# Blocked token layout for x and adj, with the h1 transpose moved from TensorE to DVE 32×32 transposes plus SBUF-to-SBUF DMAs

A Trainium2 kernel in Tile, reviewed for correctness before it was run.

## The reference

~~~python
import numpy as np
import jax
import jax.numpy as jnp
def _softmax(x, axis=-1):
    return jax.nn.softmax(x, axis=axis)
def _gelu(x):
    return jax.nn.gelu(x, approximate=True)
def _silu(x):
    return jax.nn.silu(x)
def _sigmoid(x):
    return jax.nn.sigmoid(x)
def _layernorm(x, axis=-1, eps=1e-5):
    m = jnp.mean(x, axis=axis, keepdims=True)
    v = jnp.var(x, axis=axis, keepdims=True)
    return (x - m) / jnp.sqrt(v + eps)
def _scatter_add(tgt, idx, src, axis=0):
    return tgt.at[idx].add(src)
def _segment_sum(src, seg, n):
    return jax.ops.segment_sum(src, seg, n)
kernel_name = 'mk_adj_preln_d2_adj_512_3d8471'
def setup_inputs(seed: int = 0):
    np.random.seed(seed)
    _w = jnp.asarray
    def _rec_inputs():
        import jax
        import jax.numpy as jnp
        _gk = jax.random.key(seed)
        x = -0.0003929 + 0.9999 * jax.random.normal(jax.random.fold_in(_gk, 1), (64, 256, 512), jnp.float32)
        _a = jax.random.bernoulli(jax.random.fold_in(_gk, 2), 0.0625, (256, 256))
        _a = jnp.logical_or(_a, jnp.swapaxes(_a, -1, -2))
        _a = jnp.logical_or(_a, jnp.eye(256, dtype=bool))
        _af = _a.astype(jnp.float32)
        _af = _af * jax.random.uniform(jax.random.fold_in(_gk, 3), (256, 256), jnp.float32, 0.05, 1)
        adj = _af
        return x, adj
    x, adj = _rec_inputs()
    def _L0_gnn_setup():
        import jax, jax.numpy as jnp
        import numpy as np
        B, N, D, O = (8, 4096, 512, 512)
        key = jax.random.key(seed)
        k1, k2, k3, k4 = jax.random.split(key, 4)
        x = jax.random.normal(k1, (B, N, D), dtype=jnp.float32)
        adj = jax.random.uniform(k2, (N, N), dtype=jnp.float32)
        weight = jax.random.normal(k3, (D, O), dtype=jnp.float32) * 0.02
        bias = jax.random.normal(k4, (O,), dtype=jnp.float32) * 0.02
        return {'x': x, 'adj': adj, 'weight': weight, 'bias': bias}
    _L0_gnn_all = _L0_gnn_setup()
    _L0_gnn_in = {k: v for k, v in _L0_gnn_all.items() if k in ('weight', 'bias', )}
    del _L0_gnn_all
    def _L1_gnn_setup():
        import jax, jax.numpy as jnp
        import numpy as np
        B, N, D, H = (4, 2048, 512, 8)
        HD = D // H
        key = jax.random.key(seed)
        ks = jax.random.split(key, 10)
        x = jax.random.normal(ks[0], (B, N, D), dtype=jnp.float32)
        adj = (jax.random.uniform(ks[1], (N, N)) < 0.1).astype(jnp.float32)
        s = 1.0 / np.sqrt(D)
        Wq = jax.random.normal(ks[2], (D, D), dtype=jnp.float32) * s
        Wk = jax.random.normal(ks[3], (D, D), dtype=jnp.float32) * s
        Wv = jax.random.normal(ks[4], (D, D), dtype=jnp.float32) * s
        Wo = jax.random.normal(ks[5], (D, D), dtype=jnp.float32) * s
        bq = jnp.zeros((D,), jnp.float32)
        bk = jnp.zeros((D,), jnp.float32)
        bv = jnp.zeros((D,), jnp.float32)
        bo = jnp.zeros((D,), jnp.float32)
        return {'x': x, 'adj': adj, 'Wq': Wq, 'bq': bq, 'Wk': Wk, 'bk': bk, 'Wv': Wv, 'bv': bv, 'Wo': Wo, 'bo': bo}
    _L1_gnn_all = _L1_gnn_setup()
    _L1_gnn_in = {k: v for k, v in _L1_gnn_all.items() if k in ('Wq', 'bq', 'Wk', 'bk', 'Wv', 'bv', 'Wo', 'bo', )}
    del _L1_gnn_all
    return {
        "x": x,
        "adj": adj,
        "L0_gnn_weight": _L0_gnn_in["weight"],
        "L0_gnn_bias": _L0_gnn_in["bias"],
        "L1_gnn_Wq": _L1_gnn_in["Wq"],
        "L1_gnn_bq": _L1_gnn_in["bq"],
        "L1_gnn_Wk": _L1_gnn_in["Wk"],
        "L1_gnn_bk": _L1_gnn_in["bk"],
        "L1_gnn_Wv": _L1_gnn_in["Wv"],
        "L1_gnn_bv": _L1_gnn_in["bv"],
        "L1_gnn_Wo": _L1_gnn_in["Wo"],
        "L1_gnn_bo": _L1_gnn_in["bo"],
    }
def reference(x, adj, L0_gnn_weight, L0_gnn_bias, L1_gnn_Wq, L1_gnn_bq, L1_gnn_Wk, L1_gnn_bk, L1_gnn_Wv, L1_gnn_bv, L1_gnn_Wo, L1_gnn_bo):
    import jax
    import jax.numpy as jnp
    def _L0_gnn_ref(x, adj, weight, bias):
        import jax, jax.numpy as jnp
        import numpy as np
        B, N, D, O = (8, 4096, 512, 512)
        y = jnp.einsum('nm,bmd->bnd', adj, x)
        out = jnp.einsum('bnd,do->bno', y, weight) + bias
        return out
    def _L1_gnn_ref(x, adj, Wq, bq, Wk, bk, Wv, bv, Wo, bo):
        import jax, jax.numpy as jnp
        import numpy as np
        B, N, D, H = (4, 2048, 512, 8)
        HD = D // H
        b, n, d = x.shape
        q = (x @ Wq + bq).reshape(b, n, H, HD)
        k = (x @ Wk + bk).reshape(b, n, H, HD)
        v = (x @ Wv + bv).reshape(b, n, H, HD)
        scores = jnp.einsum('bqhd,bkhd->bhqk', q, k) / jnp.sqrt(jnp.float32(HD))
        scores = scores + (1.0 - adj)[None, None, :, :] * -1000000000.0
        attn = jax.nn.softmax(scores, axis=-1)
        out = jnp.einsum('bhqk,bkhd->bqhd', attn, v).reshape(b, n, d)
        return out @ Wo + bo
    h = jnp.maximum(_layernorm(x, axis=-1), 0.0)
    x = x + _L0_gnn_ref(h, adj, L0_gnn_weight, L0_gnn_bias)
    h = jnp.maximum(_layernorm(x, axis=-1), 0.0)
    x = x + _L1_gnn_ref(h, adj, L1_gnn_Wq, L1_gnn_bq, L1_gnn_Wk, L1_gnn_bk, L1_gnn_Wv, L1_gnn_bv, L1_gnn_Wo, L1_gnn_bo)
    return x
~~~

## The kernel before

This version passed the check below.

~~~python
from contextlib import ExitStack
import concourse.bass as bass
import concourse.tile as tile
from concourse import mybir
from concourse.masks import make_identity
from concourse._compat import with_exitstack
F32 = mybir.dt.float32
I32 = mybir.dt.int32
AF = mybir.ActivationFunctionType
ALU = mybir.AluOpType
AX = mybir.AxisListType
P = 128
EPS = 1e-5
SCALE = 1.0 / 8.0
MASKED = -1000000000.0
BOUND = 1.0e22
def load_weight(nc, pool, w, name):
    t = pool.tile([P, w.shape[0] // P, w.shape[1]], F32, name=name)
    nc.sync.dma_start(t, w.rearrange("(c p) o -> p c o", p=P))
    return t
def load_row(nc, pool, b, name):
    t = pool.tile([P, b.shape[0]], F32, name=name)
    nc.sync.dma_start(t, bass.AP(tensor=b.tensor, offset=b.offset, ap=[[0, P], [1, b.shape[0]]]))
    return t
def load_column(nc, pool, b, name):
    t = pool.tile([P, b.shape[0] // P], F32, name=name)
    nc.sync.dma_start(t, b.rearrange("(c p) -> p c", p=P))
    return t
def moments(nc, pool, mv, t, src, name):
    st = pool.tile([P, nc.vector.BN_STATS_DIM], F32, tag="st", name=f"st_{name}_{t}")
    nc.vector.bn_stats(st, src)
    nc.vector.bn_aggr(mv[:, t, :], st)
def norm_scales(nc, pool, mhalf, mv, name):
    n = mv.shape[1]
    rs = pool.tile([P, n], F32, tag="rs", name=f"rs_{name}")
    nb = pool.tile([P, n], F32, tag="nb", name=f"nb_{name}")
    nc.vector.tensor_scalar(rs, mv[:, :, 1], EPS, None, op0=ALU.add)
    nc.vector.tensor_scalar(nb, mv[:, :, 0], -1.0, None, op0=ALU.mult)
    nc.gpsimd.tensor_tensor(rs, rs, mhalf[:, :n], op=ALU.pow)
    nc.gpsimd.tensor_tensor(nb, nb, rs, op=ALU.mult)
    return rs, nb
def general_path(tc, x, adj, w0, b0, wq, bq, wk, bk, wv, bv, wo, bo, out):
    nc = tc.nc
    B, N, D = x.shape
    H, HD = 8, D // 8
    DC, NT, HP = D // P, N // P, H // 2
    with ExitStack() as ctx:
        const = ctx.enter_context(tc.tile_pool(name="g_const", bufs=1))
        act = ctx.enter_context(tc.tile_pool(name="g_act", bufs=1))
        att = ctx.enter_context(tc.tile_pool(name="g_att", bufs=2))
        small = ctx.enter_context(tc.tile_pool(name="g_small", bufs=2))
        psum = ctx.enter_context(tc.tile_pool(name="g_psum", bufs=1, space=bass.MemoryType.PSUM))
        adj_sb = const.tile([P, NT, N], F32, name="g_adj")
        nc.sync.dma_start(adj_sb, adj.rearrange("(t p) m -> p t m", p=P))
        w0_sb = load_weight(nc, const, w0, "g_w0")
        wq_sb = load_weight(nc, const, wq, "g_wq")
        wk_sb = load_weight(nc, const, wk, "g_wk")
        wv_sb = load_weight(nc, const, wv, "g_wv")
        wo_sb = load_weight(nc, const, wo, "g_wo")
        b0_r = load_row(nc, const, b0, "g_b0")
        bv_r = load_row(nc, const, bv, "g_bv")
        bo_r = load_row(nc, const, bo, "g_bo")
        bq_c = load_column(nc, const, bq, "g_bq")
        bk_c = load_column(nc, const, bk, "g_bk")
        ident = const.tile([P, P], F32, name="g_ident")
        make_identity(nc, ident)
        mhalf = const.tile([P, NT], F32, name="g_mhalf")
        nc.vector.memset(mhalf, -0.5)
        adjT = const.tile([P, NT, N], F32, name="g_adjT")
        pa = psum.tile([P, NT, N], F32, tag="mm", name="g_pa", bufs=2)
        for k in range(NT):
            for t in range(NT):
                nc.tensor.transpose(pa[:, k, t * P:(t + 1) * P], adj_sb[:, t, k * P:(k + 1) * P], ident)
        nc.vector.tensor_copy(adjT, pa)
        mask = const.tile([P, NT, N], F32, name="g_mask")
        nc.vector.tensor_scalar(mask, adj_sb, -1.0, 1.0, op0=ALU.mult, op1=ALU.add)
        nc.vector.tensor_scalar(mask, mask, MASKED, None, op0=ALU.mult)
        mask_b = mask.rearrange("p t m -> p (t m)")[:, None, :].to_broadcast([P, 2, NT * N])
        def body(i):
            xt = act.tile([P, NT, D], F32, name="g_xt")
            nc.sync.dma_start(xt, x[bass.ds(i, 1)].rearrange("b (t p) d -> p (b t) d", p=P))
            mv = small.tile([P, NT, 2], F32, name="g_mv0")
            for t in range(NT):
                moments(nc, small, mv, t, xt[:, t, :], "g0")
            rs, nb = norm_scales(nc, small, mhalf, mv, "g0")
            h = act.tile([P, NT, D], F32, name="g_h")
            for t in range(NT):
                nc.scalar.activation(h[:, t, :], xt[:, t, :], AF.Relu, bias=nb[:, t:t + 1], scale=rs[:, t:t + 1])
            nc.gpsimd.tensor_tensor(xt, xt, b0_r[:, None, :].to_broadcast([P, NT, D]), op=ALU.add)
            yT = act.tile([P, DC, N], F32, name="g_yT")
            for d in range(DC):
                ps = psum.tile([P, N], F32, tag="mm", name=f"g_py{d}", bufs=2)
                for k in range(NT):
                    nc.tensor.matmul(ps, h[:, k, d * P:(d + 1) * P], adjT[:, k, :],
                                     start=(k == 0), stop=(k == NT - 1))
                nc.scalar.copy(yT[:, d, :], ps)
            x1 = act.tile([P, NT, D], F32, name="g_x1")
            mv = small.tile([P, NT, 2], F32, name="g_mv1")
            for t in range(NT):
                ps = psum.tile([P, D], F32, tag="mm", name=f"g_pw{t}", bufs=2)
                for d in range(DC):
                    nc.tensor.matmul(ps, yT[:, d, t * P:(t + 1) * P], w0_sb[:, d, :],
                                     start=(d == 0), stop=(d == DC - 1))
                nc.vector.tensor_tensor(x1[:, t, :], ps, xt[:, t, :], op=ALU.add)
                moments(nc, small, mv, t, x1[:, t, :], "g1")
            rs, nb = norm_scales(nc, small, mhalf, mv, "g1")
            h1T = act.tile([P, DC, N], F32, name="g_h1T")
            for t in range(NT):
                h1 = act.tile([P, D], F32, name="g_h1")
                nc.scalar.activation(h1, x1[:, t, :], AF.Relu, bias=nb[:, t:t + 1], scale=rs[:, t:t + 1])
                ps = psum.tile([P, DC, P], F32, tag="mm", name=f"g_ph{t}", bufs=2)
                for d in range(DC):
                    nc.tensor.transpose(ps[:, d, :], h1[:, d * P:(d + 1) * P], ident)
                nc.vector.tensor_copy(h1T[:, :, t * P:(t + 1) * P], ps)
            nc.gpsimd.tensor_tensor(x1, x1, bo_r[:, None, :].to_broadcast([P, NT, D]), op=ALU.add)
            qk = []
            for w, bias, n in ((wq_sb, bq_c, "q"), (wk_sb, bk_c, "k")):
                o = act.tile([P, HP, N], F32, name=f"g_{n}T")
                for m in range(HP):
                    ps = psum.tile([P, N], F32, tag="mm", name=f"g_p{n}{m}", bufs=2)
                    for d in range(DC):
                        nc.tensor.matmul(ps, w[:, d, m * P:(m + 1) * P], h1T[:, d, :],
                                         start=(d == 0), stop=(d == DC - 1))
                    nc.scalar.activation(o[:, m, :], ps, AF.Identity, bias=bias[:, m:m + 1])
                qk.append(o)
            v = act.tile([P, NT, D], F32, name="g_v")
            for t in range(NT):
                ps = psum.tile([P, D], F32, tag="mm", name=f"g_pv{t}", bufs=2)
                for d in range(DC):
                    nc.tensor.matmul(ps, h1T[:, d, t * P:(t + 1) * P], wv_sb[:, d, :],
                                     start=(d == 0), stop=(d == DC - 1))
                nc.vector.tensor_tensor(v[:, t, :], ps, bv_r, op=ALU.add)
            oT = act.tile([P, HP, N], F32, name="g_oT")
            for hp in range(HP):
                ps = psum.tile([P, 2, NT * N], F32, tag="sc", name=f"g_sc{hp}")
                for t in range(NT):
                    for j in range(2):
                        nc.tensor.matmul(ps[:, j, t * N:(t + 1) * N],
                                         qk[0][j * HD:(j + 1) * HD, hp, t * P:(t + 1) * P],
                                         qk[1][j * HD:(j + 1) * HD, hp, :], start=True, stop=True)
                a = att.tile([P, 2 * NT, N], F32, tag="a", name=f"g_a{hp}")
                nc.vector.scalar_tensor_tensor(a.rearrange("p (j t) m -> p j (t m)", j=2), ps, SCALE, mask_b,
                                               op0=ALU.mult, op1=ALU.add)
                nmax = small.tile([P, 2 * NT], F32, name="g_nmax")
                nc.vector.tensor_reduce(nmax, a, AX.X, ALU.max, negate=True)
                den = small.tile([P, 2 * NT], F32, name="g_den")
                for i4 in range(2 * NT):
                    nc.scalar.activation(a[:, i4, :], a[:, i4, :], AF.Exp, bias=nmax[:, i4:i4 + 1],
                                         accum_out=den[:, i4:i4 + 1])
                rden = small.tile([P, 2 * NT], F32, name="g_rden")
                nc.vector.reciprocal(rden, den)
                for i4 in range(2 * NT):
                    nc.gpsimd.tensor_scalar(a[:, i4, :], a[:, i4, :], rden[:, i4:i4 + 1], None, op0=ALU.mult)
                po = psum.tile([P, N], F32, tag="po", name=f"g_po{hp}")
                aT = att.tile([P, 2, NT, N], F32, tag="aT", name=f"g_aT{hp}")
                for j in range(2):
                    ps = psum.tile([P, NT, N], F32, tag="mm", name=f"g_tr{hp}{j}", bufs=2)
                    for k in range(NT):
                        for t in range(NT):
                            nc.tensor.transpose(ps[:, k, t * P:(t + 1) * P],
                                                a[:, j * NT + t, k * P:(k + 1) * P], ident)
                    nc.scalar.copy(aT[:, j], ps)
                    for k in range(NT):
                        nc.tensor.matmul(po[j * HD:(j + 1) * HD, :], v[:, k, (2 * hp + j) * HD:(2 * hp + j + 1) * HD],
                                         aT[:, j, k, :], start=(k == 0), stop=(k == NT - 1))
                nc.vector.tensor_copy(oT[:, hp, :], po)
            for t in range(NT):
                ps = psum.tile([P, D], F32, tag="mm", name=f"g_pp{t}", bufs=2)
                for c in range(HP):
                    nc.tensor.matmul(ps, oT[:, c, t * P:(t + 1) * P], wo_sb[:, c, :],
                                     start=(c == 0), stop=(c == HP - 1))
                nc.vector.tensor_tensor(x1[:, t, :], ps, x1[:, t, :], op=ALU.add)
            nc.sync.dma_start(out[bass.ds(i, 1)].rearrange("b (t p) d -> p (b t) d", p=P), x1)
        with tc.For_i(0, B, 1) as i:
            body(i)
@with_exitstack
def kernel_body(
    ctx: ExitStack,
    tc: tile.TileContext,
    x: bass.AP,
    adj: bass.AP,
    w0: bass.AP,
    b0: bass.AP,
    wq: bass.AP,
    bq: bass.AP,
    wk: bass.AP,
    bk: bass.AP,
    wv: bass.AP,
    bv: bass.AP,
    wo: bass.AP,
    bo: bass.AP,
    out: bass.AP,
):
    nc = tc.nc
    B, N, D = x.shape
    H, HD = 8, D // 8
    DC = D // P
    NT = N // P
    GB = 2
    T = GB * NT
    GN = GB * N
    NG = B // GB
    HQ = 2
    HF = D // 2
    assert (N, D, HD, GN) == (256, 512, 64, 512)
    keep = ctx.enter_context(tc.tile_pool(name="keep", bufs=1))
    stats = keep.tile([P, 2, NG * HQ], F32, name="stats")
    flag = keep.tile([1, 1], I32, name="flag")
    main = ExitStack()
    const = main.enter_context(tc.tile_pool(name="const", bufs=1))
    xpool = main.enter_context(tc.tile_pool(name="x", bufs=3))
    act = main.enter_context(tc.tile_pool(name="act", bufs=1))
    att = main.enter_context(tc.tile_pool(name="att", bufs=1))
    tmp = main.enter_context(tc.tile_pool(name="tmp", bufs=3))
    small = main.enter_context(tc.tile_pool(name="small", bufs=4))
    psum = main.enter_context(tc.tile_pool(name="psum", bufs=1, space=bass.MemoryType.PSUM))
    main.enter_context(tc.manual_schedule())
    free_banks, bank_of = list(range(8)), {}
    def bank(shape, name):
        i = free_banks.pop(0)
        t = psum.tile(shape, F32, tag=f"bank{i}", name=name)
        bank_of[id(t)] = (i, t)
        return t
    def give(t):
        free_banks.append(bank_of.pop(id(t))[0])
    clock, later = [0], []
    def after(delay, fn, *args):
        later.append((clock[0] + delay, len(later), fn, args))
    def tick():
        clock[0] += 1
        due = sorted(e[:2] for e in later if e[0] <= clock[0])
        run_now = [e for d in due for e in later if e[:2] == d]
        later[:] = [e for e in later if e[0] > clock[0]]
        for _, _, fn, args in run_now:
            fn(*args)
    X, H0, Q, K, V, OT, HO = {}, {}, {}, {}, {}, {}, {}
    def load(g):
        X[g] = xpool.tile([P, T, D], F32, tag="x", name=f"x_{g}")
        src = x[g * GB:(g + 1) * GB].rearrange("b (t p) d -> p (b t) d", p=P)
        for t in range(0, T, 1 if g == 0 else T):
            e = t + (1 if g == 0 else T)
            nc.sync.dma_start(X[g][:, t:e, :], src[:, t:e, :])
    def quarter(xt, i, k):
        return xt[:, k * NT:(k + 1) * NT, i * HF:(i + 1) * HF]
    load(0)
    adj_sb = tmp.tile([P, NT, N], F32, tag="u", name="adj_sb")
    nc.sync.dma_start(adj_sb, adj.rearrange("(t p) m -> p t m", p=P))
    w0_sb = load_weight(nc, const, w0, "w0_sb")
    b0_r = load_row(nc, const, b0, "b0_r")
    wq_sb = load_weight(nc, const, wq, "wq_sb")
    bq_c = load_column(nc, const, bq, "bq_c")
    wk_sb = load_weight(nc, const, wk, "wk_sb")
    bk_c = load_column(nc, const, bk, "bk_c")
    wv_sb = load_weight(nc, const, wv, "wv_sb")
    bv_c = const.tile([P, DC], F32, name="bv_c")
    wo_sb = const.tile([P, DC, D], F32, name="wo_sb")
    wo_v = wo.rearrange("(q h f r) o -> h r q f o", q=HQ, h=4, f=2)
    bv_v = bv.rearrange("(q h f r) -> h r q f", q=HQ, h=4, f=2)
    for h in range(4):
        for q in range(HQ):
            nc.sync.dma_start(wo_sb[32 * h:32 * h + 32, 2 * q:2 * q + 2, :], wo_v[h, :, q])
            nc.sync.dma_start(bv_c[32 * h:32 * h + 32, 2 * q:2 * q + 2], bv_v[h, :, q])
    bo_r = load_row(nc, const, bo, "bo_r")
    ident = const.tile([P, P], F32, name="ident")
    make_identity(nc, ident)
    mhalf = const.tile([P, T], F32, name="mhalf")
    nc.vector.memset(mhalf, -0.5)
    ones = const.tile([P, HD], F32, name="ones")
    nc.vector.memset(ones, 1.0)
    adjT = const.tile([P, NT, N], F32, name="adjT")
    pa = bank([P, NT, N], "pa")
    for k in range(NT):
        for t in range(NT):
            nc.tensor.transpose(pa[:, k, t * P:(t + 1) * P], adj_sb[:, t, k * P:(k + 1) * P], ident)
    nc.vector.tensor_copy(adjT, pa)
    give(pa)
    maskT = const.tile([P, NT, N], F32, name="maskT")
    maskT_f = maskT.rearrange("p k n -> p (k n)")
    top = const.tile([P, N], F32, name="top")
    top_b = top[:, None, :].to_broadcast([P, 2 * NT, N])
    def masks():
        nc.vector.tensor_scalar(maskT, adjT, -1.0, 1.0, op0=ALU.mult, op1=ALU.add)
        nc.vector.tensor_scalar(maskT, maskT, MASKED, None, op0=ALU.mult)
        nc.vector.tensor_scalar(adj_sb, adj_sb, -1.0, 1.0, op0=ALU.mult, op1=ALU.add)
        nc.vector.tensor_scalar(adj_sb, adj_sb, MASKED, None, op0=ALU.mult)
        rowmax = small.tile([P, NT], F32, tag="rowmax", name="rowmax", bufs=1)
        nc.vector.tensor_reduce(rowmax, adj_sb, AX.X, ALU.max)
        spread = tmp.tile([P, NT, P], F32, tag="u", name="spread")
        nc.vector.tensor_copy(spread, rowmax[:, :, None].to_broadcast([P, NT, P]))
        pt = bank([P, N], "pt")
        for t in range(NT):
            nc.tensor.transpose(pt[:, t * P:(t + 1) * P], spread[:, t, :], ident)
        nc.vector.tensor_copy(top, pt)
        give(pt)
    def out_bias():
        bvb = tmp.tile([P, DC, P], F32, tag="u", name="bvb")
        nc.vector.tensor_copy(bvb, bv_c[:, :, None].to_broadcast([P, DC, P]))
        ps = bank([P, D], "pbo")
        for d in range(DC):
            nc.tensor.matmul(ps, bvb[:, d, :], wo_sb[:, d, :], start=(d == 0), stop=(d == DC - 1))
        nc.vector.tensor_tensor(bo_r, ps, bo_r, op=ALU.add)
        give(ps)
    def weight_sums(eng, w, name):
        def part(i, j):
            return w[:, 2 * j:2 * j + 2, i * HF:(i + 1) * HF]
        s = {n: const.tile([P, 2, HF], F32, name=f"{name}_{n}") for n in ("s1", "s2", "s4")}
        eng.tensor_tensor(s["s1"], part(1, 0), part(1, 1), op=ALU.add)
        eng.tensor_tensor(s["s2"], s["s1"], part(0, 0), op=ALU.subtract)
        eng.tensor_tensor(part(1, 0), part(0, 0), part(1, 0), op=ALU.subtract)
        eng.tensor_tensor(s["s4"], part(0, 1), s["s2"], op=ALU.subtract)
        s.update(a11=part(0, 0), a12=part(0, 1), a22=part(1, 1), s3=part(1, 0))
        return s
    class Halves:
        def __init__(self, name, chunks):
            self.chunks = chunks
            self.t = {n: act.tile([P, 2, N], F32, tag="t", name=f"{n}_{name}", bufs=8)
                      for n in ("t1", "t2", "t3", "t4")}
        def b(self, j, k, c):
            return self.chunks[2 * j + c][:, k * N:(k + 1) * N]
        def operand(self, n, c):
            return self.b(int(n[1]) - 1, int(n[2]) - 1, c) if n[0] == "b" else self.t[n][:, c, :]
        def sums(self, eng, c, which=("t1", "t2", "t3", "t4")):
            args = {"t1": ("b12", "b11"), "t2": ("b22", "t1"), "t3": ("b22", "b12"), "t4": ("b21", "t2")}
            for n in which:
                p, q = args[n]
                eng.tensor_tensor(self.t[n][:, c, :], self.operand(p, c), self.operand(q, c), op=ALU.subtract)
    def product(ps, s, a, halves, b, by_token, start=True, stop=True):
        for m in range(2):
            for c in range(2):
                w, y = s[a][:, c, :], halves.operand(b, c)
                lhs, rhs = (y, w) if by_token else (w, y)
                nc.tensor.matmul(ps[:, m, :], lhs[:, m * P:(m + 1) * P], rhs, start=(start and m + c == 0), stop=(c == 1),
                                 skip_group_check=True)
    def project(s, halves, by_token, name, read, finish, first_half_first=False):
        def new(n):
            return bank([P, 2, N], f"{name}{n}")
        pa = new("a")
        product(pa, s, "a11", halves, "b11", by_token, stop=False)
        u1 = read(pa, 1)
        yield
        if first_half_first:
            pc = new("c")
            product(pc, s, "s1", halves, "t1", by_token, stop=False)
            yield
        pb = new("b")
        product(pb, s, "a12", halves, "b21", by_token)
        finish(pb, u1, 0, 0)
        give(pb)
        yield
        product(pa, s, "s2", halves, "t2", by_token, start=False, stop=False)
        u2 = read(pa, 2)
        yield
        if not first_half_first:
            pc = new("c")
            product(pc, s, "s1", halves, "t1", by_token, stop=False)
            yield
        product(pa, s, "s3", halves, "t3", by_token, start=False)
        u3 = read(pa, 3)
        finish(pc, u3, 1, 1)
        read(pa, 4)
        give(pa)
        yield
        pd = new("d")
        product(pd, s, "a22", halves, "t4", by_token)
        finish(pd, u3, 1, 0)
        give(pd)
        yield
        product(pc, s, "s4", halves, "b22", by_token, start=False)
        finish(pc, u2, 0, 1)
        give(pc)
        yield
    def partial(name, n):
        return tmp.tile([P, 2, N], F32, tag="u", name=f"u{n}_{name}")
    def add(o, ps, u):
        nc.vector.tensor_tensor(o, ps, u, op=ALU.add)
    RESIDUAL = {1: (0, 0), 2: (0, 1), 3: (1, 1), 4: (1, 0)}
    def ready(g, start):
        xt = X[g]
        mv = small.tile([P, T, 2], F32, tag="mv", name=f"mv0_{g}")
        h = {}
        def scales():
            h["rs"], h["nb"] = norm_scales(nc, small, mhalf, mv, f"0_{g}")
            H0[g] = act.tile([P, T, D], F32, tag="h", name=f"h_{g}")
        def relu(t):
            nc.scalar.activation(H0[g][:, t, :], xt[:, t, :], AF.Relu,
                                 bias=h["nb"][:, t:t + 1], scale=h["rs"][:, t:t + 1])
            nc.gpsimd.tensor_tensor(xt[:, t, :], xt[:, t, :], b0_r, op=ALU.add)
        for t in range(T):
            after(start + t, moments, nc, small, mv, t, xt[:, t, :], f"0_{g}")
        after(start + T, scales)
        for t in range(T):
            after(start + T + 3 + t, relu, t)
    H1, H1T = {}, {}
    def layer0(g):
        xt, h = X[g], H0.pop(g)
        yT = act.tile([P, DC, GN], F32, tag="bT", name=f"yT_{g}")
        halves = Halves(f"y_{g}", [yT[:, d, :] for d in range(DC)])
        for d in (0, 2, 1, 3):
            ps = bank([P, GN], f"py_{g}_{d}")
            for b in range(GB):
                for k in range(NT):
                    nc.tensor.matmul(ps[:, b * N:(b + 1) * N], h[:, b * NT + k, d * P:(d + 1) * P],
                                     adjT[:, k, :], start=(k == 0), stop=(k == NT - 1))
            nc.scalar.copy(yT[:, d, :], ps)
            give(ps)
            if d >= 2:
                halves.sums(nc.gpsimd, d - 2, ("t1", "t2"))
            if d == 3:
                for c in range(2):
                    halves.sums(nc.gpsimd, c, ("t3", "t4"))
            yield
        mv = small.tile([P, T, 2], F32, tag="mv", name=f"mv1_{g}")
        st = [small.tile([P, 2, nc.vector.BN_STATS_DIM], F32, tag="st1", name=f"st1_{g}_{t}", bufs=8) for t in range(T)]
        h1 = H1[g] = act.tile([P, T, D], F32, tag="h", name=f"h1_{g}")
        done = []
        def read(ps, n):
            o = quarter(xt, *RESIDUAL[n])
            add(o, ps, o)
        def finish(ps, u, i, k):
            o = quarter(xt, i, k)
            add(o, ps, o)
            for t in range(NT):
                nc.vector.bn_stats(st[k * NT + t][:, i, :], o[:, t, :])
            done.append(k)
            if done.count(k) == 2:
                s = slice(k * NT, (k + 1) * NT)
                for t in range(k * NT, (k + 1) * NT):
                    nc.vector.bn_aggr(mv[:, t, :], st[t])
                rs, nb = norm_scales(nc, small, mhalf, mv[:, s, :], f"1_{g}_{k}")
                for t in range(NT):
                    nc.scalar.activation(h1[:, k * NT + t, :], xt[:, k * NT + t, :], AF.Relu,
                                         bias=nb[:, t:t + 1], scale=rs[:, t:t + 1])
        yield from project(W0, halves, True, f"w_{g}", read, finish)
    def queries_keys(g):
        xt, h1 = X[g], H1.pop(g)
        h1T = act.tile([P, DC, GN], F32, tag="bT", name=f"h1T_{g}")
        halves = H1T[g] = Halves(f"h_{g}", [h1T[:, d, :] for d in range(DC)])
        for t in range(T):
            ps = bank([P, DC, P], f"ph_{g}_{t}")
            for d in range(DC):
                nc.tensor.transpose(ps[:, d, :], h1[:, t, d * P:(d + 1) * P], ident)
            if t % 2:
                nc.vector.tensor_copy(h1T[:, :, t * P:(t + 1) * P], ps)
            else:
                nc.scalar.copy(h1T[:, :, t * P:(t + 1) * P], ps)
            give(ps)
        for c in range(2):
            halves.sums(nc.gpsimd, c, ("t1", "t2"))
        for c in range(2):
            halves.sums(nc.gpsimd, c, ("t3", "t4"))
        yield
        def out_bias_add(t):
            nc.gpsimd.tensor_tensor(xt[:, t, :], xt[:, t, :], bo_r, op=ALU.add)
        for s, bias, store, n in ((WQ, bq_c, Q, "q"), (WK, bk_c, K, "k")):
            store[g] = {}
            def read(ps, m):
                if m == 4:
                    return
                u = partial(f"{n}_{g}", m)
                for c in range(2):
                    f = 2 * (m == 3) + c
                    nc.scalar.activation(u[:, c, :], ps[:, c, :], AF.Identity, bias=bias[:, f:f + 1])
                return u
            def finish(ps, u, i, k):
                o = store[g][i, k] = act.tile([P, 2, N], F32, tag=f"{n}{i}{k}", name=f"{n}_{g}_{i}{k}")
                add(o, ps, u)
            if n == "k":
                for t in range(T):
                    after(2 * t + 1, out_bias_add, t)
            yield from project(s, halves, False, f"{n}_{g}", read, finish)
    def values(g):
        halves = H1T.pop(g)
        V[g] = {}
        def read(ps, m):
            if m == 4:
                return
            u = partial(f"v_{g}", m)
            nc.scalar.copy(u, ps)
            return u
        def finish(ps, u, i, k):
            o = V[g][i, k] = act.tile([P, NT, HF], F32, tag=f"v{i}{k}", name=f"v_{g}_{i}{k}")
            add(o, ps, u)
        yield from project(WV, halves, True, f"v_{g}", read, finish)
    def post(g):
        xt = X.pop(g)
        halves = HO.pop(g)
        done = []
        def read(ps, n):
            o = quarter(xt, *RESIDUAL[n])
            add(o, ps, o)
        def finish(ps, u, i, k):
            o = quarter(xt, i, k)
            add(o, ps, o)
            done.append(k)
            if done.count(k) == 2:
                nc.sync.dma_start(out[g * GB + k].rearrange("(t p) d -> p t d", p=P), xt[:, k * NT:(k + 1) * NT, :])
        yield from project(WO, halves, True, f"o_{g}", read, finish, first_half_first=g == NG - 1)
    A, AS = {}, {}
    def score(g, qd):
        for c in range(2):
            for b in range(GB):
                ps = [bank([P, NT * N], f"sc_{g}_{qd}_{c}{b}_{j}") for j in range(2)]
                q, k = Q[g][qd, b], K[g][qd, b]
                for kt in range(NT):
                    for j in range(2):
                        nc.tensor.matmul(ps[j][:, kt * N:(kt + 1) * N],
                                         k[j * HD:(j + 1) * HD, c, kt * P:(kt + 1) * P],
                                         q[j * HD:(j + 1) * HD, c, :], start=True, stop=True)
                a = A[c, b] = att.tile([P, 2 * NT, N], F32, tag=f"a{c}{b}", name=f"a_{g}_{qd}_{c}{b}")
                for j in range(2):
                    nc.vector.scalar_tensor_tensor(a[:, j * NT:(j + 1) * NT, :].rearrange("p k n -> p (k n)"),
                                                   ps[j], SCALE, maskT_f, op0=ALU.mult, op1=ALU.add)
                    give(ps[j])
                nc.gpsimd.tensor_tensor(a, a, top_b, op=ALU.subtract)
                after(3 + 2 * c + b, exponent, a)
                after(5 + 2 * c + b, key_sum, g, qd, c, b)
    def exponent(a):
        nc.scalar.activation(a, a, AF.Exp)
    def key_sum(g, qd, c, b):
        s = AS[c, b] = att.tile([P, 2, N], F32, tag=f"as{c}{b}", name=f"as_{g}_{qd}_{c}{b}")
        a4 = A[c, b].rearrange("p (j k) n -> p j k n", j=2)
        nc.gpsimd.tensor_tensor(s, a4[:, :, 0, :], a4[:, :, 1, :], op=ALU.add)
    def attend(g, qd):
        po = [bank([P, GN], f"pav_{g}_{qd}_{f}") for f in range(2)]
        pd = bank([P, GN], f"pden_{g}_{qd}")
        for b in range(GB):
            v = V[g][qd, b]
            for k in range(NT):
                for f in range(2):
                    for h in range(4):
                        nc.tensor.matmul(po[f][h * 32:(h + 1) * 32, b * N:(b + 1) * N],
                                         v[:, k, h * HD + f * 32:h * HD + f * 32 + 32],
                                         A[h // 2, b][:, (h % 2) * NT + k, :],
                                         start=(k == 0), stop=(k == NT - 1), tile_position=(0, h * 32))
        for b in range(GB):
            for h in range(4):
                nc.tensor.matmul(pd[h * 32:(h + 1) * 32, b * N:(b + 1) * N], ones[:, 0:32], AS[h // 2, b][:, h % 2, :],
                                 start=True, stop=True, tile_position=(0, h * 32))
        i = g * HQ + qd
        den = tmp.tile([P, GN], F32, tag="den", name=f"den_{g}_{qd}", bufs=1)
        rden = tmp.tile([P, GN], F32, tag="rden", name=f"rden_{g}_{qd}", bufs=1)
        o = [act.tile([P, GN], F32, tag="oT", name=f"oT_{g}_{qd}_{f}", bufs=6) for f in range(2)]
        chunks = OT.setdefault(g, [])
        chunks += o
        nc.scalar.activation(den, pd, AF.Identity, accum_out=stats[:, 0, i:i + 1])
        give(pd)
        def invert(c):
            nc.vector.reciprocal(rden[:, c * P:(c + 1) * P], den[:, c * P:(c + 1) * P])
        def divide():
            for f in range(2):
                nc.vector.tensor_tensor(o[f], po[f], rden, op=ALU.mult)
                give(po[f])
            nc.scalar.activation(den, rden, AF.Identity, accum_out=stats[:, 1, i:i + 1])
            if qd == (0 if g == NG - 1 else 1):
                HO[g] = Halves(f"o_{g}", chunks)
                for c in range(2):
                    HO[g].sums(nc.gpsimd, c, ("t1",))
            if qd == 1:
                for which in ("t2",), ("t3", "t4"):
                    for c in range(2):
                        HO[g].sums(nc.gpsimd, c, which)
        for c in range(4):
            after(1 + c, invert, c)
        after(5, divide)
    def run(gen, steps=99):
        for _ in zip(range(steps), gen):
            tick()
    ready(0, 0)
    load(1)
    for _ in range(T + 1):
        tick()
    W0 = weight_sums(nc.gpsimd, w0_sb, "w0")
    for _ in range(T + 2):
        tick()
    first = layer0(0)
    run(first, 1)
    masks()
    run(first, 3)
    WQ = weight_sums(nc.gpsimd, wq_sb, "wq")
    run(first)
    first = queries_keys(0)
    run(first, 1)
    WK = weight_sums(nc.gpsimd, wk_sb, "wk")
    run(first, 5)
    WV = weight_sums(nc.gpsimd, wv_sb, "wv")
    out_bias()
    ready(1, 0)
    run(first)
    WO = weight_sums(nc.gpsimd, wo_sb, "wo")
    score(0, 0)
    run(values(0))
    run(layer0(1))
    for g in range(NG):
        attend(g, 0)
        score(g, 1)
        tick()
        if g > 0:
            run(post(g - 1))
        if g + 2 < NG:
            load(g + 2)
            ready(g + 2, 6)
        if g + 1 < NG:
            run(queries_keys(g + 1))
        for _ in range(8 if g == 0 or g + 1 == NG else 0):
            tick()
        attend(g, 1)
        if g + 1 < NG:
            score(g + 1, 0)
        tick()
        if g + 1 < NG:
            run(values(g + 1))
        if g + 2 < NG:
            run(layer0(g + 2))
    while later:
        tick()
    bad = tmp.tile([P, 2 * NG * HQ], F32, tag="u", name="bad")
    worst = small.tile([P, 1], F32, tag="worst", name="worst", bufs=1)
    nc.vector.tensor_scalar(bad, stats.rearrange("p s i -> p (s i)"), BOUND, None, op0=ALU.is_gt)
    nc.vector.tensor_reduce(worst, bad, AX.X, ALU.max)
    last = post(NG - 1)
    run(last, 4)
    pf = bank([1, 1], "pf")
    nc.tensor.matmul(pf, worst, ones[:, 0:1], start=True, stop=True)
    nc.vector.tensor_copy(flag, pf)
    give(pf)
    run(last)
    main.close()
    again = nc.values_load(flag[0:1, 0:1], min_val=0, max_val=P)
    with tc.If(again > 0):
        general_path(tc, x, adj, w0, b0, wq, bq, wk, bk, wv, bv, wo, bo, out)
_INS = ['x', 'adj', 'L0_gnn_weight', 'L0_gnn_bias', 'L1_gnn_Wq', 'L1_gnn_bq', 'L1_gnn_Wk', 'L1_gnn_bk',
        'L1_gnn_Wv', 'L1_gnn_bv', 'L1_gnn_Wo', 'L1_gnn_bo']
_OUTS = [((64, 256, 512), 'float32')]
def kernel(**inputs):
    import numpy as _np
    import concourse.bacc as _bacc
    import concourse.tile as _tile
    from concourse import mybir as _mybir
    from concourse.bass_utils import run_bass_kernel_spmd as _run
    nc = _bacc.Bacc("TRN2", target_bir_lowering=False, num_devices=1)
    arrays, args = {}, []
    for name in _INS:
        a = _np.ascontiguousarray(inputs[name])
        arrays[f"in_{name}_dram"] = a
        args.append(nc.dram_tensor(f"in_{name}_dram", a.shape, _mybir.dt.from_np(a.dtype), kind="ExternalInput").ap())
    for i, (shape, dtype) in enumerate(_OUTS):
        dt = _mybir.dt.from_np(_np.dtype(dtype))
        args.append(nc.dram_tensor(f"out_{i}_dram", shape, dt, kind="ExternalOutput").ap())
    with _tile.TileContext(nc) as tc:
        kernel_body(tc, *args)
    r = _run(nc, [arrays], core_ids=[0])
    got = tuple(r.results[0][f"out_{i}_dram"] for i in range(len(_OUTS)))
    return got[0]
~~~

## The change

The change takes the h1 transposes off TensorE and PSUM. Tokens are loaded in a blocked order, so that a DVE 32×32 block transpose followed by sixteen SBUF-to-SBUF DMAs per graph gives `h1T` in natural token order. `adjT` is built in the same blocked order on both axes, the mask stays natural, and `divide` permutes the attention output back to the blocked order so that it meets the residual. The space for the `r` tiles comes from halving the `t` slots, with the output-side sums moved to `out_sums` so that one set of `t1`..`t4` is live at a time.

~~~diff
--- before.py
+++ after.py
@@ -233,17 +233,23 @@
         later[:] = [e for e in later if e[0] > clock[0]]
         for _, _, fn, args in run_now:
             fn(*args)
     X, H0, Q, K, V, OT, HO = {}, {}, {}, {}, {}, {}, {}
+    NI = P // 32
+    def by_block(dram, i):
+        return dram.rearrange("k (i t b) d -> i b k t d", i=NI, t=NT)[i]
     def load(g):
         X[g] = xpool.tile([P, T, D], F32, tag="x", name=f"x_{g}")
-        src = x[g * GB:(g + 1) * GB].rearrange("b (t p) d -> p (b t) d", p=P)
-        for t in range(0, T, 1 if g == 0 else T):
-            e = t + (1 if g == 0 else T)
-            nc.sync.dma_start(X[g][:, t:e, :], src[:, t:e, :])
+        src = x[g * GB:(g + 1) * GB]
+        for k in range(GB):
+            for i in range(NI):
+                nc.sync.dma_start(X[g][32 * i:32 * i + 32, k * NT:(k + 1) * NT, :], by_block(src, i)[:, k])
     def quarter(xt, i, k):
         return xt[:, k * NT:(k + 1) * NT, i * HF:(i + 1) * HF]
     load(0)
+    adj_r = tmp.tile([P, NT, N], F32, tag="u", name="adj_r")
+    for i in range(NI):
+        nc.sync.dma_start(adj_r[32 * i:32 * i + 32], by_block(adj[None], i)[:, 0])
     adj_sb = tmp.tile([P, NT, N], F32, tag="u", name="adj_sb")
     nc.sync.dma_start(adj_sb, adj.rearrange("(t p) m -> p t m", p=P))
     w0_sb = load_weight(nc, const, w0, "w0_sb")
     b0_r = load_row(nc, const, b0, "b0_r")
@@ -267,20 +273,30 @@
     nc.vector.memset(mhalf, -0.5)
     ones = const.tile([P, HD], F32, name="ones")
     nc.vector.memset(ones, 1.0)
     adjT = const.tile([P, NT, N], F32, name="adjT")
+    adj_p = tmp.tile([P, NT, N], F32, tag="u", name="adj_p")
+    for u in range(NT):
+        nc.vector.tensor_copy(adj_p[:, u, :].rearrange("p (t i b) -> p i t b", i=NI, t=NT),
+                              adj_r[:, u, :].rearrange("p (i t b) -> p i t b", i=NI, t=NT))
     pa = bank([P, NT, N], "pa")
-    for k in range(NT):
-        for t in range(NT):
-            nc.tensor.transpose(pa[:, k, t * P:(t + 1) * P], adj_sb[:, t, k * P:(k + 1) * P], ident)
+    for t in range(NT):
+        for u in range(NT):
+            nc.tensor.transpose(pa[:, t, u * P:(u + 1) * P],
+                                adj_p[:, u, t * P:(t + 1) * P], ident)
     nc.vector.tensor_copy(adjT, pa)
     give(pa)
     maskT = const.tile([P, NT, N], F32, name="maskT")
     maskT_f = maskT.rearrange("p k n -> p (k n)")
     top = const.tile([P, N], F32, name="top")
     top_b = top[:, None, :].to_broadcast([P, 2 * NT, N])
     def masks():
-        nc.vector.tensor_scalar(maskT, adjT, -1.0, 1.0, op0=ALU.mult, op1=ALU.add)
+        pm = bank([P, NT, N], "pm")
+        for k in range(NT):
+            for t in range(NT):
+                nc.tensor.transpose(pm[:, k, t * P:(t + 1) * P], adj_sb[:, t, k * P:(k + 1) * P], ident)
+        nc.vector.tensor_scalar(maskT, pm, -1.0, 1.0, op0=ALU.mult, op1=ALU.add)
+        give(pm)
         nc.vector.tensor_scalar(maskT, maskT, MASKED, None, op0=ALU.mult)
         nc.vector.tensor_scalar(adj_sb, adj_sb, -1.0, 1.0, op0=ALU.mult, op1=ALU.add)
         nc.vector.tensor_scalar(adj_sb, adj_sb, MASKED, None, op0=ALU.mult)
         rowmax = small.tile([P, NT], F32, tag="rowmax", name="rowmax", bufs=1)
@@ -299,8 +315,9 @@
         for d in range(DC):
             nc.tensor.matmul(ps, bvb[:, d, :], wo_sb[:, d, :], start=(d == 0), stop=(d == DC - 1))
         nc.vector.tensor_tensor(bo_r, ps, bo_r, op=ALU.add)
         give(ps)
+    W = {}
     def weight_sums(eng, w, name):
         def part(i, j):
             return w[:, 2 * j:2 * j + 2, i * HF:(i + 1) * HF]
         s = {n: const.tile([P, 2, HF], F32, name=f"{name}_{n}") for n in ("s1", "s2", "s4")}
@@ -312,9 +329,9 @@
         return s
     class Halves:
         def __init__(self, name, chunks):
             self.chunks = chunks
-            self.t = {n: act.tile([P, 2, N], F32, tag="t", name=f"{n}_{name}", bufs=8)
+            self.t = {n: act.tile([P, 2, N], F32, tag="t", name=f"{n}_{name}", bufs=4)
                       for n in ("t1", "t2", "t3", "t4")}
         def b(self, j, k, c):
             return self.chunks[2 * j + c][:, k * N:(k + 1) * N]
         def operand(self, n, c):
@@ -327,10 +344,10 @@
     def product(ps, s, a, halves, b, by_token, start=True, stop=True):
         for m in range(2):
             for c in range(2):
                 w, y = s[a][:, c, :], halves.operand(b, c)
-                lhs, rhs = (y, w) if by_token else (w, y)
-                nc.tensor.matmul(ps[:, m, :], lhs[:, m * P:(m + 1) * P], rhs, start=(start and m + c == 0), stop=(c == 1),
+                lhs, rhs = (y[:, m * P:(m + 1) * P], w) if by_token else (w[:, m * P:(m + 1) * P], y)
+                nc.tensor.matmul(ps[:, m, :], lhs, rhs, start=(start and m + c == 0), stop=(c == 1),
                                  skip_group_check=True)
     def project(s, halves, by_token, name, read, finish, first_half_first=False):
         def new(n):
             return bank([P, 2, N], f"{name}{n}")
@@ -389,9 +406,9 @@
             after(start + t, moments, nc, small, mv, t, xt[:, t, :], f"0_{g}")
         after(start + T, scales)
         for t in range(T):
             after(start + T + 3 + t, relu, t)
-    H1, H1T = {}, {}
+    H1T = {}
     def layer0(g):
         xt, h = X[g], H0.pop(g)
         yT = act.tile([P, DC, GN], F32, tag="bT", name=f"yT_{g}")
         halves = Halves(f"y_{g}", [yT[:, d, :] for d in range(DC)])
@@ -410,9 +427,9 @@
                     halves.sums(nc.gpsimd, c, ("t3", "t4"))
             yield
         mv = small.tile([P, T, 2], F32, tag="mv", name=f"mv1_{g}")
         st = [small.tile([P, 2, nc.vector.BN_STATS_DIM], F32, tag="st1", name=f"st1_{g}_{t}", bufs=8) for t in range(T)]
-        h1 = H1[g] = act.tile([P, T, D], F32, tag="h", name=f"h1_{g}")
+        h1 = act.tile([P, T, D], F32, tag="h", name=f"h1_{g}")
         done = []
         def read(ps, n):
             o = quarter(xt, *RESIDUAL[n])
             add(o, ps, o)
@@ -429,30 +446,29 @@
                 rs, nb = norm_scales(nc, small, mhalf, mv[:, s, :], f"1_{g}_{k}")
                 for t in range(NT):
                     nc.scalar.activation(h1[:, k * NT + t, :], xt[:, k * NT + t, :], AF.Relu,
                                          bias=nb[:, t:t + 1], scale=rs[:, t:t + 1])
-        yield from project(W0, halves, True, f"w_{g}", read, finish)
+        yield from project(W["0"], halves, True, f"w_{g}", read, finish)
+        h1T = H1T[g] = act.tile([P, DC, GN], F32, tag="bT", name=f"h1T_{g}")
+        for k in range(GB):
+            r = act.tile([P, DC * NI, NT, 32], F32, tag=f"r{k}", name=f"r_{g}_{k}")
+            for t in range(NT):
+                nc.vector.transpose(r[:, :, t, :], h1[:, k * NT + t, :].rearrange("p (j b) -> p j b", b=32))
+            blocks = r.rearrange("p (d j) t b -> p j d (t b)", j=NI)
+            for i in range(NI):
+                for j in range(NI):
+                    nc.sync.dma_start(h1T[32 * j:32 * j + 32, :, k * N + 64 * i:k * N + 64 * i + 64],
+                                      blocks[32 * i:32 * i + 32, j])
     def queries_keys(g):
-        xt, h1 = X[g], H1.pop(g)
-        h1T = act.tile([P, DC, GN], F32, tag="bT", name=f"h1T_{g}")
+        xt, h1T = X[g], H1T[g]
         halves = H1T[g] = Halves(f"h_{g}", [h1T[:, d, :] for d in range(DC)])
-        for t in range(T):
-            ps = bank([P, DC, P], f"ph_{g}_{t}")
-            for d in range(DC):
-                nc.tensor.transpose(ps[:, d, :], h1[:, t, d * P:(d + 1) * P], ident)
-            if t % 2:
-                nc.vector.tensor_copy(h1T[:, :, t * P:(t + 1) * P], ps)
-            else:
-                nc.scalar.copy(h1T[:, :, t * P:(t + 1) * P], ps)
-            give(ps)
         for c in range(2):
             halves.sums(nc.gpsimd, c, ("t1", "t2"))
         for c in range(2):
             halves.sums(nc.gpsimd, c, ("t3", "t4"))
-        yield
         def out_bias_add(t):
             nc.gpsimd.tensor_tensor(xt[:, t, :], xt[:, t, :], bo_r, op=ALU.add)
-        for s, bias, store, n in ((WQ, bq_c, Q, "q"), (WK, bk_c, K, "k")):
+        for n, bias, store in (("q", bq_c, Q), ("k", bk_c, K)):
             store[g] = {}
             def read(ps, m):
                 if m == 4:
                     return
@@ -466,9 +482,9 @@
                 add(o, ps, u)
             if n == "k":
                 for t in range(T):
                     after(2 * t + 1, out_bias_add, t)
-            yield from project(s, halves, False, f"{n}_{g}", read, finish)
+            yield from project(W[n], halves, False, f"{n}_{g}", read, finish)
     def values(g):
         halves = H1T.pop(g)
         V[g] = {}
         def read(ps, m):
@@ -479,9 +495,9 @@
             return u
         def finish(ps, u, i, k):
             o = V[g][i, k] = act.tile([P, NT, HF], F32, tag=f"v{i}{k}", name=f"v_{g}_{i}{k}")
             add(o, ps, u)
-        yield from project(WV, halves, True, f"v_{g}", read, finish)
+        yield from project(W["v"], halves, True, f"v_{g}", read, finish)
     def post(g):
         xt = X.pop(g)
         halves = HO.pop(g)
         done = []
@@ -493,9 +509,9 @@
             add(o, ps, o)
             done.append(k)
             if done.count(k) == 2:
                 nc.sync.dma_start(out[g * GB + k].rearrange("(t p) d -> p t d", p=P), xt[:, k * NT:(k + 1) * NT, :])
-        yield from project(WO, halves, True, f"o_{g}", read, finish, first_half_first=g == NG - 1)
+        yield from project(W["o"], halves, True, f"o_{g}", read, finish, first_half_first=g == NG - 1)
     A, AS = {}, {}
     def score(g, qd):
         for c in range(2):
             for b in range(GB):
@@ -512,15 +528,21 @@
                                                    ps[j], SCALE, maskT_f, op0=ALU.mult, op1=ALU.add)
                     give(ps[j])
                 nc.gpsimd.tensor_tensor(a, a, top_b, op=ALU.subtract)
                 after(3 + 2 * c + b, exponent, a)
-                after(5 + 2 * c + b, key_sum, g, qd, c, b)
+                after((5 if qd == 0 else 9) + 2 * c + b, key_sum, g, qd, c, b)
     def exponent(a):
         nc.scalar.activation(a, a, AF.Exp)
     def key_sum(g, qd, c, b):
         s = AS[c, b] = att.tile([P, 2, N], F32, tag=f"as{c}{b}", name=f"as_{g}_{qd}_{c}{b}")
         a4 = A[c, b].rearrange("p (j k) n -> p j k n", j=2)
         nc.gpsimd.tensor_tensor(s, a4[:, :, 0, :], a4[:, :, 1, :], op=ALU.add)
+    def out_sums(g, which=("t1", "t2", "t3", "t4")):
+        if g not in HO:
+            HO[g] = Halves(f"o_{g}", OT[g])
+        for n in which:
+            for c in range(2):
+                HO[g].sums(nc.gpsimd, c, (n,))
     def attend(g, qd):
         po = [bank([P, GN], f"pav_{g}_{qd}_{f}") for f in range(2)]
         pd = bank([P, GN], f"pden_{g}_{qd}")
         for b in range(GB):
@@ -547,19 +569,17 @@
         def invert(c):
             nc.vector.reciprocal(rden[:, c * P:(c + 1) * P], den[:, c * P:(c + 1) * P])
         def divide():
             for f in range(2):
-                nc.vector.tensor_tensor(o[f], po[f], rden, op=ALU.mult)
+                for k in range(GB):
+                    src, den_k = (t[:, k * N:(k + 1) * N].rearrange("p (i t b) -> p i t b", i=NI, t=NT)
+                                  for t in (po[f], rden))
+                    dst = o[f][:, k * N:(k + 1) * N].rearrange("p (t i b) -> p i t b", i=NI, t=NT)
+                    nc.vector.tensor_tensor(dst, src, den_k, op=ALU.mult)
                 give(po[f])
             nc.scalar.activation(den, rden, AF.Identity, accum_out=stats[:, 1, i:i + 1])
-            if qd == (0 if g == NG - 1 else 1):
-                HO[g] = Halves(f"o_{g}", chunks)
-                for c in range(2):
-                    HO[g].sums(nc.gpsimd, c, ("t1",))
-            if qd == 1:
-                for which in ("t2",), ("t3", "t4"):
-                    for c in range(2):
-                        HO[g].sums(nc.gpsimd, c, which)
+            if g == NG - 1:
+                out_sums(g, ("t1",) if qd == 0 else ("t2", "t3", "t4"))
         for c in range(4):
             after(1 + c, invert, c)
         after(5, divide)
     def run(gen, steps=99):
@@ -568,31 +588,33 @@
     ready(0, 0)
     load(1)
     for _ in range(T + 1):
         tick()
-    W0 = weight_sums(nc.gpsimd, w0_sb, "w0")
+    W["0"] = weight_sums(nc.gpsimd, w0_sb, "w0")
     for _ in range(T + 2):
         tick()
     first = layer0(0)
     run(first, 1)
     masks()
     run(first, 3)
-    WQ = weight_sums(nc.gpsimd, wq_sb, "wq")
+    W["q"] = weight_sums(nc.gpsimd, wq_sb, "wq")
     run(first)
     first = queries_keys(0)
     run(first, 1)
-    WK = weight_sums(nc.gpsimd, wk_sb, "wk")
+    W["k"] = weight_sums(nc.gpsimd, wk_sb, "wk")
     run(first, 5)
-    WV = weight_sums(nc.gpsimd, wv_sb, "wv")
+    W["v"] = weight_sums(nc.gpsimd, wv_sb, "wv")
     out_bias()
     ready(1, 0)
     run(first)
-    WO = weight_sums(nc.gpsimd, wo_sb, "wo")
+    W["o"] = weight_sums(nc.gpsimd, wo_sb, "wo")
     score(0, 0)
     run(values(0))
     run(layer0(1))
     for g in range(NG):
         attend(g, 0)
+        if g > 0:
+            out_sums(g - 1)
         score(g, 1)
         tick()
         if g > 0:
             run(post(g - 1))
~~~

## The check

The check is the build for the chip, then a run in the instruction-level simulator with its race detector on. The run must end, and the outputs must be finite and agree with the reference within bounds. The ways it can end:

A. it passes
B. a data race: two accesses to the same memory (SBUF, PSUM or DRAM) that nothing orders, a PSUM bank conflict among them
C. a semaphore race: a wait that different increments can meet, or an increment or clear that is not ordered with a wait and can change what the wait sees
D. deadlock or hang: instructions wait on each other for ever, whether the build finds the cycle, the simulator stops, or the run times out
E. NaN or inf turns up in an output or on the way
F. wrong values: finite, but they differ from the reference by more than the check allows
G. a read of memory that was never written or still holds another tile's data, or an access out of bounds
H. the build refuses the kernel: no space, an operand or instruction that the hardware rules do not allow, or a check of the builder such as low-precision accumulation
I. the chip stops the program with an error

## The review, before the run

**Token layout, the riskiest part.** `by_block` splits tokens as `"k (i t b) d -> i b k t d"` with i=4, t=2, b=32. After `load`, partition 32i+b of tile t therefore holds token 64i+32t+b. Call this the blocked position (t, 32i+b).

- `adjT`: `adj_r` permutes the rows and `adj_p` permutes the columns from (i t b) to (t i b). The transposes then give `adjT[p', t, u*128+p] = adj[n(u,p), n(t,p')]`. That matches a blocked `h` and yields blocked columns in `yT`. The W0 product lands on blocked rows of `xt`, so it is consistent.
- `h1T`: the DVE transposes 32×32 blocks independently, as the Trainium skill's VectorE page states. So `r[32i+c, J, t, b]` is token 64i+32t+b, feature 32J+c. With J=4d+j, the DMA fills `h1T[32j+c, d, k*256+64i+(t b)]`. This is natural order, and i, j, k cover the whole tile.
- Q, K, V, `maskT` (now from the natural `pm`) and `top` are all natural, so the columns of `po` are natural queries.
- `divide` reads (i t b) and writes (t i b), so `o` is blocked again. `post` then adds blocked rows to blocked `xt`.
- The store is unchanged: `out[g * GB + k].rearrange("(t p) d -> p t d", p=P)`. It sends position (t, 32i+b) to row 128t+32i+b, while the data there is token 64i+32t+b. The two agree only when 32i = 96t, that is (t,i) = (0,0) or (1,3). The other six of eight 32-row blocks, 192 of 256 rows per graph, go to the wrong rows. For example, token 64 is written to row 32 and token 32 to row 128. No later code undoes this.

**Could the fallback hide it?** `general_path` is natural throughout and would rewrite `out`, but only if a sum in `stats` exceeds 1e22. Scores here are of order one and `top` is subtracted before `exponent`, so the flag stays 0.

**`t` slots, 8 → 4.**
- The sets follow in sequence: y, h (through `values`), y, then o(g-1), h(g+1), and so on. `out_sums(g - 1)` comes after `layer0(g+1)` is fully emitted, and `post(g-1)` ends before `queries_keys(g+1)`.
- The tight case is g=31. `divide` of `attend(31,0)` fires at tick 5, just after step 4 of `post(30)`, which is the last use of that set's `t1`. Only the new `t1` is written then; t2..t4 wait for the second `divide`. No slot cycle.

**Other single slots.**
- `bT`: `yT` is fully read before `h1T` is first written, and `values` ends before the next `yT`.
- `h`: `h1` is last read by the DVE transposes, before the next `relu`.
- `r0`/`r1`: Tile orders the next transpose after the DMAs.
- `u`: three slots hold `adj_r`, `adj_sb` and `adj_p`; `spread` reuses a finished one.

**Space.** `t` gives back 4×2048 B per partition and `r0`+`r1` take 2×4096 B, so the total is unchanged.

**Ticks.**
- `key_sum` for qd=1 is due by tick 12. At least 16 ticks pass before `attend(g,1)`: 22 in the middle, 23 for g=0, 16 for g=31.
- `divide` of `attend(g-1,1)` is due at 5 and gets at least 8 ticks before `out_sums`.
- `ready(g+2, 6)` needs 16 ticks and gets 22.
- `out_bias()` runs after six q steps, before k queues `out_bias_add`. `W["k"]` exists by then.

**Banks.** `pm` is taken and given inside `masks` with all eight free.

**Operands.** The divide has three free dimensions and one PSUM input. The Trainium skill's PSUM page allows one PSUM tensor input to a VectorE instruction.

**Races, uninitialised reads.** Every new access goes through tracked tiles, and all regions are written before they are read.

**Least trusted place:** the output DMA in `post`. The values are finite and the residual alone makes the row mix-up far larger than any tolerance.

A 3%, B 2%, C 1%, D 2%, E 1%, F 87%, G 1%, H 3%, I 0%

Forecast: F

## The result

The version gave wrong values.

~~~text
output 0 (64, 256, 512): relative error 5.264e-01 (under 2e-2 is asked for); farthest at (54, 104, 68): 15.44761848449707 for 2.442662239074707
~~~

## The repair

A later version passed the same check. Against the failing version:

~~~diff
--- before.py
+++ after.py
@@ -509,7 +509,9 @@
             add(o, ps, o)
             done.append(k)
             if done.count(k) == 2:
-                nc.sync.dma_start(out[g * GB + k].rearrange("(t p) d -> p t d", p=P), xt[:, k * NT:(k + 1) * NT, :])
+                for i in range(NI):
+                    nc.sync.dma_start(by_block(out[g * GB:(g + 1) * GB], i)[:, k],
+                                      xt[32 * i:32 * i + 32, k * NT:(k + 1) * NT, :])
         yield from project(W["o"], halves, True, f"o_{g}", read, finish, first_half_first=g == NG - 1)
     A, AS = {}, {}
     def score(g, qd):
~~~

## Why

The fault is a layout mismatch at the last store. The change gives `X[g]` a new token order and leaves the write to `out` in the old one.

`by_block` views a graph's tokens as `"k (i t b) d -> i b k t d"` with four values of i, two of t and 32 of b. `load` uses it for `X[g][32 * i:32 * i + 32, k * NT:(k + 1) * NT, :]`. Partition 32i+b of tile t therefore holds token 64i+32t+b.

Every term added to `xt` afterwards respects that order. `adjT` is built from `adj_p`, so `yT` comes out with blocked columns and the W0 product lands on blocked rows. `h1T` is put back into natural order, and the mask stays natural, so attention runs in natural order. `divide` then reads `(i t b)` and writes `(t i b)`, so the Wo product also lands on blocked rows.

The store in `post` still read:

`nc.sync.dma_start(out[g * GB + k].rearrange("(t p) d -> p t d", p=P), xt[:, k * NT:(k + 1) * NT, :])`

It sends partition 32i+b of tile t to row 128t+32i+b, while the token there is 64i+32t+b. These are equal only when i = 3t, that is for (t,i) = (0,0) and (1,3). Rows 0–31 and 224–255 of each graph are right; the other 192 of 256 rows hold another token's result.

The reported element fits. Row 104 is t=0, i=3, b=8, so the kernel put token 200 there. The result for token 104 (i=1, t=1, b=8) went to row 128+32+8 = 168. Both rows contain finite values, so only the comparison notices: 15.44761848449707 stands against 2.442662239074707, and the relative error is 5.264e-01.

The repair replaces that one store with four per graph: `by_block(out[g * GB:(g + 1) * GB], i)[:, k]` from `xt[32 * i:32 * i + 32, k * NT:(k + 1) * NT, :]`. The destination is now the same view as the source of the load, so row 64i+32t+b receives token 64i+32t+b. This is a cure, since the data reaches its proper address. The diff touches nothing else, and the repaired version passed. So the blocked `adjT`, the DVE transposes with their DMAs into `h1T`, the permuting `divide`, the four `t` slots, `out_sums` and the later `key_sum` are not at fault.

The evidence leaves some things open. The tool prints one element and one total, not a map of the wrong rows, so the 192-row pattern is arithmetic from the code. An error below 1 with three quarters of the rows misplaced suggests that rows of a graph share a large common part, but the formula of the relative error is not shown. That the fallback `general_path` did not run is inferred: it stores in natural order from a natural load and would have overwritten `out`.

## On a chip

Yes: the addresses of the store are fixed by its access patterns, so a chip would write the same rows to the wrong places, and nothing in that store, whose addresses are all in bounds, would raise an error. This rests on the code; no chip run is shown.

## The review in hindsight

The review named the fault and chose F. The step that decided it was following the token layout through the whole kernel to the write of `out`, including a line the diff does not touch. It noted "The store is unchanged", set 128t+32i+b against 64i+32t+b, and found agreement in only two of eight blocks.

It then closed the way out that could have hidden the fault: `general_path` would rewrite `out` only if a sum in `stats` exceeded the bound. The failing result is consistent with the flag staying at zero.

The other suspicions were closed with counts: four `t` slots, the due ticks of `key_sum` and `divide`, and the space given back against the space taken by `r0` and `r1`. The repaired version keeps all of those lines and passes, which bears them out. No real flaw in the reasoning appears.

## What to carry to other kernels

When a change permutes the layout at a load, list every place where that tensor leaves the permuted order, the final store first, and check each even if the diff does not show it. Write the load's and the store's maps as index formulas and equate them; here one equation, i = 3t, showed which rows survive. This permutation error kept shapes, bounds and finiteness intact, so checks of those could not find it; index arithmetic and the comparison against a reference did.
